# Final residual sum and second layer norm respread over PE, DVE and ACT, with new semaphores, PSUM operands and loop order

A Trainium2 kernel in raw Bass, reviewed for correctness before it was run.

## The reference

~~~python
import numpy as np
import jax
import jax.numpy as jnp
def _softmax(x, axis=-1):
    return jax.nn.softmax(x, axis=axis)
def _gelu(x):
    return jax.nn.gelu(x, approximate=True)
def _silu(x):
    return jax.nn.silu(x)
def _sigmoid(x):
    return jax.nn.sigmoid(x)
def _layernorm(x, axis=-1, eps=1e-05):
    m = jnp.mean(x, axis=axis, keepdims=True)
    v = jnp.var(x, axis=axis, keepdims=True)
    return (x - m) / jnp.sqrt(v + eps)
def _scatter_add(tgt, idx, src, axis=0):
    return tgt.at[idx].add(src)
def _segment_sum(src, seg, n):
    return jax.ops.segment_sum(src, seg, n)
kernel_name = 'mk_seq_postln_d1_jaxref_r8_aacaab'
def setup_inputs(seed: int=0):
    np.random.seed(seed)
    _w = jnp.asarray
    def _L0_attn_setup():
        import jax, jax.numpy as jnp
        import numpy as np
        NUM_HEADS = 16
        key = jax.random.key(seed)
        x = jax.random.normal(key, (4, 256, 128), dtype=jnp.float32)
        return {'x': x}
    _L0_attn_in = _L0_attn_setup()
    def _L0_ffn_setup():
        import jax, jax.numpy as jnp
        import numpy as np
        E, K, NG, TG = (64, 8, 8, 4)
        CAP = 128
        SCALE = 2.5
        def _route(x_flat, gate_weight, e_bias):
            T = x_flat.shape[0]
            logits = x_flat.astype(jnp.float32) @ gate_weight.astype(jnp.float32).T
            scores = jax.nn.sigmoid(logits)
            sfc = scores + e_bias[None, :]
            group_scores = jax.lax.top_k(sfc.reshape(T, NG, E // NG), 2)[0].sum(-1)
            _, gidx = jax.lax.top_k(group_scores, TG)
            gmask = jnp.zeros((T, NG), jnp.float32).at[jnp.arange(T)[:, None], gidx].set(1.0)
            smask = jnp.repeat(gmask, E // NG, axis=1)
            tmp = jnp.where(smask > 0, sfc, 0.0)
            _, topk_idx = jax.lax.top_k(tmp, K)
            topk_w = jnp.take_along_axis(scores, topk_idx, axis=1)
            topk_w = topk_w / (topk_w.sum(-1, keepdims=True) + 1e-20)
            return (topk_idx, topk_w * SCALE)
        def _moe_forward(hidden_states, gate_weight, e_bias, w1, w2, w3, shared_gate, shared_up, shared_down):
            B, S, H = hidden_states.shape
            T = B * S
            x = hidden_states.reshape(T, H)
            topk_idx, topk_w = _route(x, gate_weight, e_bias)
            Sk = T * K
            flat_e = topk_idx.reshape(-1)
            order = jnp.argsort(flat_e)
            sorted_e = flat_e[order]
            counts = jax.ops.segment_sum(jnp.ones((Sk,), jnp.int32), flat_e, num_segments=E)
            offsets = jnp.cumsum(counts) - counts
            pos = jnp.arange(Sk) - offsets[sorted_e]
            tok_sorted = x[order // K]
            xe = jnp.zeros((E, CAP, H), x.dtype).at[sorted_e, pos].set(tok_sorted, mode='drop')
            h = jax.nn.silu(jnp.einsum('ech,efh->ecf', xe, w1)) * jnp.einsum('ech,efh->ecf', xe, w3)
            ye = jnp.einsum('ecf,ehf->ech', h, w2)
            pos_c = jnp.minimum(pos, CAP - 1)
            vals = ye[sorted_e, pos_c]
            vals = jnp.where((pos < CAP)[:, None], vals, 0.0)
            flat_w = topk_w.reshape(-1)[order].astype(vals.dtype)
            flat_t = (jnp.arange(Sk) // K)[order]
            out = jax.ops.segment_sum(vals * flat_w[:, None], flat_t, num_segments=T)
            shared = jax.nn.silu(x @ shared_gate.T) * (x @ shared_up.T) @ shared_down.T
            return (out + shared).reshape(B, S, H)
        key = jax.random.key(seed)
        ks = jax.random.split(key, 9)
        B, S, H, F = (1, 256, 128, 64)
        bound = 1.0 / 32.0
        return {'hidden_states': jax.random.normal(ks[0], (B, S, H), jnp.float32), 'gate_weight': jax.random.uniform(ks[1], (E, H), jnp.float32, -bound, bound), 'e_bias': jnp.zeros((E,), jnp.float32), 'w1': jax.random.normal(ks[2], (E, F, H), jnp.float32) * 0.02, 'w2': jax.random.normal(ks[3], (E, H, F), jnp.float32) * 0.02, 'w3': jax.random.normal(ks[4], (E, F, H), jnp.float32) * 0.02, 'shared_gate': jax.random.normal(ks[5], (2 * F, H), jnp.float32) * 0.02, 'shared_up': jax.random.normal(ks[6], (2 * F, H), jnp.float32) * 0.02, 'shared_down': jax.random.normal(ks[7], (H, 2 * F), jnp.float32) * 0.02}
    _L0_ffn_in = _L0_ffn_setup()
    _d = {'L0_attn_x': _L0_attn_in['x'], 'L0_ffn_gate_weight': _L0_ffn_in['gate_weight'], 'L0_ffn_e_bias': _L0_ffn_in['e_bias'], 'L0_ffn_w1': _L0_ffn_in['w1'], 'L0_ffn_w2': _L0_ffn_in['w2'], 'L0_ffn_w3': _L0_ffn_in['w3'], 'L0_ffn_shared_gate': _L0_ffn_in['shared_gate'], 'L0_ffn_shared_up': _L0_ffn_in['shared_up'], 'L0_ffn_shared_down': _L0_ffn_in['shared_down']}
    _x0 = _d['L0_attn_x']
    _d['L0_attn_x'] = jax.random.normal(jax.random.fold_in(jax.random.key(seed), 1), (8, 512, 128), dtype=_x0.dtype)
    del _x0
    return _d
def reference(L0_attn_x, L0_ffn_gate_weight, L0_ffn_e_bias, L0_ffn_w1, L0_ffn_w2, L0_ffn_w3, L0_ffn_shared_gate, L0_ffn_shared_up, L0_ffn_shared_down):
    def _L0_attn_ref(x):
        import jax, jax.numpy as jnp
        import numpy as np
        NUM_HEADS = 16
        B, T, D = x.shape
        H = NUM_HEADS
        hd = D // H
        xh = x.reshape(B, T, H, hd)
        x_centered = xh - jnp.mean(xh, axis=1, keepdims=True)
        corr = jnp.einsum('bthd,bThd->bhtT', x_centered, x_centered)
        corr = jax.nn.softmax(corr, axis=-1)
        out = jnp.einsum('bhtT,bThd->bthd', corr, xh)
        return out.reshape(B, T, D)
    def _L0_ffn_ref(hidden_states, gate_weight, e_bias, w1, w2, w3, shared_gate, shared_up, shared_down):
        import jax, jax.numpy as jnp
        import numpy as np
        E, K, NG, TG = (64, 8, 8, 4)
        CAP = 128
        SCALE = 2.5
        def _route(x_flat, gate_weight, e_bias):
            T = x_flat.shape[0]
            logits = x_flat.astype(jnp.float32) @ gate_weight.astype(jnp.float32).T
            scores = jax.nn.sigmoid(logits)
            sfc = scores + e_bias[None, :]
            group_scores = jax.lax.top_k(sfc.reshape(T, NG, E // NG), 2)[0].sum(-1)
            _, gidx = jax.lax.top_k(group_scores, TG)
            gmask = jnp.zeros((T, NG), jnp.float32).at[jnp.arange(T)[:, None], gidx].set(1.0)
            smask = jnp.repeat(gmask, E // NG, axis=1)
            tmp = jnp.where(smask > 0, sfc, 0.0)
            _, topk_idx = jax.lax.top_k(tmp, K)
            topk_w = jnp.take_along_axis(scores, topk_idx, axis=1)
            topk_w = topk_w / (topk_w.sum(-1, keepdims=True) + 1e-20)
            return (topk_idx, topk_w * SCALE)
        def _moe_forward(hidden_states, gate_weight, e_bias, w1, w2, w3, shared_gate, shared_up, shared_down):
            B, S, H = hidden_states.shape
            T = B * S
            x = hidden_states.reshape(T, H)
            topk_idx, topk_w = _route(x, gate_weight, e_bias)
            Sk = T * K
            flat_e = topk_idx.reshape(-1)
            order = jnp.argsort(flat_e)
            sorted_e = flat_e[order]
            counts = jax.ops.segment_sum(jnp.ones((Sk,), jnp.int32), flat_e, num_segments=E)
            offsets = jnp.cumsum(counts) - counts
            pos = jnp.arange(Sk) - offsets[sorted_e]
            tok_sorted = x[order // K]
            xe = jnp.zeros((E, CAP, H), x.dtype).at[sorted_e, pos].set(tok_sorted, mode='drop')
            h = jax.nn.silu(jnp.einsum('ech,efh->ecf', xe, w1)) * jnp.einsum('ech,efh->ecf', xe, w3)
            ye = jnp.einsum('ecf,ehf->ech', h, w2)
            pos_c = jnp.minimum(pos, CAP - 1)
            vals = ye[sorted_e, pos_c]
            vals = jnp.where((pos < CAP)[:, None], vals, 0.0)
            flat_w = topk_w.reshape(-1)[order].astype(vals.dtype)
            flat_t = (jnp.arange(Sk) // K)[order]
            out = jax.ops.segment_sum(vals * flat_w[:, None], flat_t, num_segments=T)
            shared = jax.nn.silu(x @ shared_gate.T) * (x @ shared_up.T) @ shared_down.T
            return (out + shared).reshape(B, S, H)
        return _moe_forward(hidden_states, gate_weight, e_bias, w1, w2, w3, shared_gate, shared_up, shared_down)
    x = L0_attn_x
    x = _layernorm(x + _L0_attn_ref(x), axis=-1)
    x = _layernorm(x + _L0_ffn_ref(x, L0_ffn_gate_weight, L0_ffn_e_bias, L0_ffn_w1, L0_ffn_w2, L0_ffn_w3, L0_ffn_shared_gate, L0_ffn_shared_up, L0_ffn_shared_down), axis=-1)
    return x
_drawn_inputs = setup_inputs
def setup_inputs(seed=0):
    import zlib
    import numpy as np
    out = dict(_drawn_inputs(seed))
    spreads = {'L0_ffn_e_bias': (0.0, 0.8)}
    factors = {'L0_ffn_gate_weight': 8.0,
     'L0_ffn_w1': 8.0,
     'L0_ffn_w2': 8.0,
     'L0_ffn_w3': 8.0,
     'L0_ffn_shared_gate': 8.0,
     'L0_ffn_shared_up': 8.0,
     'L0_ffn_shared_down': 8.0}
    for name, (base, spread) in spreads.items():
        noise = np.random.default_rng([zlib.crc32(name.encode()), seed]).standard_normal(out[name].shape)
        drawn = base * np.exp(spread * noise) if base else spread * noise
        out[name] = jnp.asarray(drawn.astype(out[name].dtype))
    for name, factor in factors.items():
        out[name] = (out[name] * factor).astype(out[name].dtype)
    return out
~~~

## The kernel before

This version passed the check below.

Parts that the change does not touch are left out, as marked.

~~~python
from contextlib import ExitStack
import concourse.bass as bass
from concourse import mybir
ALU = mybir.AluOpType
ACT = mybir.ActivationFunctionType
AX = mybir.AxisListType
F32 = mybir.dt.float32
BF16 = mybir.dt.bfloat16
I32 = mybir.dt.int32
U32 = mybir.dt.uint32
P = 128
BATCHES, TOKENS, DIM = 8, 512, 128
HEADS = 16
HD = DIM // HEADS
TILES = TOKENS // P
VCOLS = HD + 1
PARTS = 3
ROWS = 6 * HD
HEAD_ROWS = 64
SHIFT_LIMIT = 60.0
EXPERTS, TOP, GROUPS, TOP_GROUPS = 64, 8, 8, 4
PER_GROUP = EXPERTS // GROUPS
CAP = 128
SLOTS = EXPERTS * CAP
FF = 64
SCALE = 2.5
NORM_EPS = 1e-5
ALL_TOKENS = BATCHES * TOKENS
REC = DIM + EXPERTS + 1
W_COL, TOK_COL = DIM, DIM + EXPERTS
SUMS = 4
ACC_ROWS = ALL_TOKENS + CAP
GROUP_OF = 4
STEPS = EXPERTS // GROUP_OF
BELOW_ALL = -1e30
LARGEST_LOG = 1e19
QUAD = 4
QUADS = HEADS // QUAD
UNITS = 2 * QUADS
SLOTS_PER_BATCH = 2 * UNITS
CHUNKS = 2 * HEADS
BANK = {"mean": 0, "lr0": 0, "lr1": 1, "xt": 0, "gate": 1, "logits": 0, "up": 0, "lr2": 1, "down": 0, "lr3": 1,
        "pos": 0, "lr4": 1, "totals": 0, "lr5": 1, "lr6": 0, "lr7": 1}
SLOT_OF = {"mean": 0, "lr0": 4, "lr1": 5, "xt": 5, "logits": 6, "gate": 6, "up": 7, "lr2": 9, "down": 9, "lr3": 11,
           "pos": 12, "lr4": 13, "totals": 13, "lr5": 14, "lr6": 15, "lr7": 15}
COPY_SLOT = {0: 7, 1: 10, 2: 14, 3: 2}
TURN_SLOT = {0: 8, 1: 10, 2: 14, 3: 2}
PREP_JOBS = ["mean"] + [f"lr{j}" for j in range(8)]
POST_JOBS = ["xt", "logits", "gate", "up", "down", "pos", "totals"]
WEIGHT_JOBS = EXPERTS // 4 + EXPERTS // 8
PHASES = {"prologue": ["mean"], "first": PREP_JOBS, "mid": list(SLOT_OF), "last": POST_JOBS, "epilogue": POST_JOBS}
RUNS = {"prologue": 1, "first": 1, "mid": BATCHES - 2, "last": 1, "epilogue": 1}
PREP_STEPS = ["high", "rest", "middle", "low", "r24", "r40", "l0", "l24", "l40",
              "square", "norms", "largest", "slow", "neg_small", "shift"]
POST_STEPS = (["y"] + [f"stats{i}" for i in range(4)] + [f"moments{i}" for i in range(4)]
              + ["veps", "r2", "vr2", "corr", "rstd"] + [f"x1_{i}" for i in range(4)]
              + ["g1", "s1", "scores", "sfc", "hi4", "lo4", "hi2", "t2", "u2", "lo2", "hi1", "t1", "u1",
                 "lo1", "gs", "ge", "gt", "geL", "beats", "rank", "keep", "tmp", "tmp0"]
              + [f"top{i}" for i in range(4)] + [f"rest{i}" for i in range(4)]
              + ["mask", "maskb", "wsel", "wsum", "wsum2", "wrec", "recw",
                 "kept", "room", "key"] + [f"slots{i}" for i in range(4)] + ["index"])
ACT_POST_STEPS = ["log", "rstd0", "exp_gate", "gate_log", "gate_sigmoid"]
SUM_STEPS = ["a01", "a23", "sum", "y"] + [f"stats{i}" for i in range(4)] + [f"moments{i}" for i in range(4)]
OUT_STEPS = ["veps", "r2", "vr2", "corr", "rstd"] + [f"out{i}" for i in range(4)]
def post_norm_block(nc, x, gate_w, e_bias, w1, w2, w3, s_gate, s_up, s_down, out):
    with ExitStack() as ctx:
        def sb(name, shape, dt=F32):
            return ctx.enter_context(nc.sbuf_tensor(name, shape, dt))
        def psum(name, shape, dt=F32):
            return ctx.enter_context(nc.psum_tensor(name, shape, dt))
        def sem(name):
            return ctx.enter_context(nc.semaphore(name))
        records = nc.dram_tensor("records", (SLOTS, REC), F32, kind="Internal").ap()
        sums = [nc.dram_tensor(f"sums{j}", (ACC_ROWS, DIM), F32, kind="Internal").ap() for j in range(SUMS)]
        ident = sb("ident", [P, P])
        ident_b = sb("ident_b", [P, P], BF16)
        mean_w = sb("mean_w", [P, P])
# ... lines 78 to 92 left out
        X = sb("X", [P, BATCHES * TILES * DIM])
        V = sb("V", [P, TILES, HEADS, VCOLS])
# ... lines 95 to 102 left out
        AK = sb("AK", [P, TILES, HEADS, HEAD_ROWS], BF16)
        AQ = sb("AQ", [P, TILES, HEADS, HEAD_ROWS], BF16)
        LR = sb("LR", [P, HEADS // 2, 2, TOKENS], BF16)
        E = sb("E", [P, 2, QUAD, 2, TOKENS])
        OT = sb("OT", [P, TOKENS])
        rden = sb("rden", [P, TILES, QUAD])
        O = sb("O", [P, TILES, DIM])
# ... lines 110 to 152 left out
        best = sb("best", [P, TILES, 8])
        index = sb("index", [P, TILES * 8], U32)
        rec = sb("rec", [P, TILES, REC])
        Z = sb("Z", [P, BATCHES * TILES * DIM])
        w2bd = E[:, :, :, :, :].rearrange("p a b c d -> p (a b c d)").rearrange("p (r c) -> p r c", c=2 * DIM)
        free_f32 = AK[:, :, :, :].rearrange("p a b c -> p (a b c)").bitcast(F32)
        slots_flat = X[:, 0:4 * GROUP_OF * REC]
        slots_in = X[:, 0:4 * GROUP_OF * REC].rearrange("p (s r) -> p s r", s=4)
        eh = X[:, 4 * GROUP_OF * REC:4 * GROUP_OF * REC + 2 * GROUP_OF * FF].rearrange(
            "p (s i f) -> p s i f", s=2, i=GROUP_OF)
        xeT = free_f32[:, 0:2 * GROUP_OF * CAP].rearrange("p (s c) -> p s c", s=2)
        h = free_f32[:, 8 * CAP:8 * CAP + 8 * FF].rearrange("p (s f) -> p s f", s=2)
        ehT = free_f32[:, 8 * CAP + 8 * FF:12 * CAP + 8 * FF].rearrange("p (s c) -> p s c", s=2)
        ye = centred[:, 0:2, :].rearrange("p s (i d) -> p s i d", i=GROUP_OF)
        weight = sb("weight", [P, 4, GROUP_OF])
        number = sb("number", [P, 4, GROUP_OF])
        target = sb("target", [P, 2, GROUP_OF], U32)
        last_y = [O, x1]
        last_stats = sb("last_stats", [P, 2, TILES, 6])
        last_moments = sb("last_moments", [P, 2, TILES, 2])
        last_log = sb("last_log", [P, 2, TILES])
        last_rstd0 = sb("last_rstd0", [P, 2, TILES])
        last_rstd = sb("last_rstd", [P, 2, TILES])
        sums_in = LR[:, :, :, :].rearrange("p a b c -> p (a b c)").bitcast(F32).rearrange("p (s t) -> p s t", s=8)
        normed = AQ[:, :, :, :].rearrange("p a b c -> p (a b c)").bitcast(F32).rearrange("p (s t) -> p s t", s=4)
        S = psum("S", [P, 4, 512])
        PV = [psum(f"PV{o}", [P, 512]) for o in range(2)]
        M = [psum(f"M{o}", [P, 512]) for o in range(2)]
        Mb = [m[:, :].bitcast(BF16) for m in M]
        setup = sem("setup")
        constants = sem("constants")
        x_loaded = sem("x_loaded")
        small_loaded = sem("small_loaded")
        small_turned = sem("small_turned")
        small_ready = sem("small_ready")
        weights_loaded = sem("weights_loaded")
# ... lines 189 to 217 left out
        x_copied = sem("x_copied")
        up_done = sem("up_done")
        exp_up = sem("exp_up")
        silu = sem("silu")
        sigmoid = sem("sigmoid")
        h_turned = sem("h_turned")
        h_copied = sem("h_copied")
        down_done = sem("down_done")
        weighted = sem("weighted")
        taken = sem("taken")
        added = [sem(f"added{j}") for j in range(SUMS)]
        parts_loaded = [sem(f"parts_loaded{j}") for j in range(2)]
        summed = sem("summed")
        normed_out = sem("normed_out")
        act_fin = sem("act_fin")
        stored = [sem(f"stored{j}") for j in range(2)]
        carrier = sem("carrier")
        block = ctx.enter_context(nc.Block())
        def wait(eng, s, value):
            if isinstance(value, int):
                if value > 0:
                    eng.wait_ge(s, value)
            else:
                eng.wait_ge(s, value)
                eng.sem_inc(carrier, 1)
        def jobs_before(phase, b, bank):
            n = 0
            for name, jobs in PHASES.items():
                here = sum(BANK[j] == bank for j in jobs)
                if name == phase:
                    return n + (here * (b - 1) if name == "mid" else 0)
                n += here * RUNS[name]
        def job(phase, b, name):
            bank = BANK[name]
            here = [j for j in PHASES[phase] if BANK[j] == bank]
            return bank, jobs_before(phase, b, bank) + here.index(name)
        epilogue_end = [jobs_before("epilogue", 0, o) + sum(BANK[j] == o for j in POST_JOBS) for o in range(2)]
        def prep_at(q, step):
            return q * len(PREP_STEPS) + PREP_STEPS.index(step) + 1
        def post_at(p, step):
            return p * len(POST_STEPS) + POST_STEPS.index(step) + 1
        def act_post_at(p, step):
            return p * len(ACT_POST_STEPS) + ACT_POST_STEPS.index(step) + 1
        def sum_at(q, step):
            return q * len(SUM_STEPS) + SUM_STEPS.index(step) + 1
        def out_at(q, step):
            return q * len(OUT_STEPS) + OUT_STEPS.index(step) + 1
        def tokens_of(t, q, i=0, n=TILES):
            return t[:, bass.ds(q * TILES * DIM + i * DIM, n * DIM)]
        def iterations(eng, body):
            body("first", 0)
            with eng.Fori(1, BATCHES - 1) as b:
                body("mid", b)
            body("last", BATCHES - 1)
        SETUP = 16
        @block.sync
        def _(sp):
            for q in range(BATCHES):
                if q > 0:
                    sp.wait_ge(x_loaded, 16 * q)
                sp.dma_start(tokens_of(X, q).rearrange("p (i d) -> p i d", i=TILES),
                             x[q].rearrange("(i p) d -> p i d", p=P)).then_inc(x_loaded, 16)
                if q == 0:
                    sp.dma_start(small_w[0:EXPERTS, 0, :], gate_w).then_inc(small_loaded, 16)
                    sp.dma_start(small_w[:, 1, :], s_gate).then_inc(small_loaded, 16)
                    sp.dma_start(small_w[:, 2, :], s_up).then_inc(small_loaded, 16)
                    sp.dma_start(small_w[:, 3, :], s_down).then_inc(small_loaded, 16)
                    sp.dma_start(bias[:, :], e_bias.rearrange("(a e) -> a e", a=1).to_broadcast([P, EXPERTS])
                                 ).then_inc(small_loaded, 16)
            sp.wait_ge(setup, SETUP)
            sp.wait_ge(small_ready, 3)
            sp.dma_start(records.rearrange("(e c) r -> c e r", c=CAP),
                         blank[:, :].unsqueeze(1).to_broadcast([P, EXPERTS, REC])).then_inc(records_blank, 16)
            for j in range(SUMS):
                sp.dma_start(sums[j].rearrange("(p r) d -> p r d", p=P),
                             blank[:, 0:DIM].unsqueeze(1).to_broadcast([P, ACC_ROWS // P, DIM])
                             ).then_inc(dram_blank, 16)
            sp.dma_start(w13[0:FF, :, :], w1.rearrange("e f h -> f e h")).then_inc(weights_loaded, 16)
            sp.dma_start(w13[FF:P, :, :], w3.rearrange("e f h -> f e h")).then_inc(weights_loaded, 16)
            sp.dma_start(w2n[:, :, :], w2.rearrange("e h f -> h e f")).then_inc(weights_loaded, 16)
            sp.wait_ge(scattered, 16 * BATCHES * TILES * TOP)
            def load_slots(s, u):
                if not isinstance(s, int) or s >= 4:
                    wait(sp, x_turned, s - 3)
                    wait(sp, taken, s - 3)
                if not isinstance(s, int) or s >= 1:
                    wait(sp, slots_loaded, 16 * s)
                sp.dma_start(slots_in[:, u, :].rearrange("p (i r) -> p i r", i=GROUP_OF),
                             records[bass.ds(s * GROUP_OF * CAP, GROUP_OF * CAP), :].rearrange("(i c) r -> c i r", c=CAP)
                             ).then_inc(slots_loaded, 16)
            for s in range(4):
                load_slots(s, s)
            with sp.Fori(1, STEPS // 4) as r:
                for u in range(4):
                    load_slots(4 * r + u, u)
            for j in range(SUMS):
                sp.wait_ge(added[j], 16 * STEPS)
            def load_parts(q, u):
                if not isinstance(q, int) or q >= 2:
                    wait(sp, summed, sum_at(q - 2, "a23"))
                for j in range(SUMS):
                    sp.dma_start(sums_in[:, SUMS * u + j, :].rearrange("p (i d) -> p i d", i=TILES),
                                 sums[j][bass.ds(q * TOKENS, TOKENS), :].rearrange("(i p) d -> p i d", p=P)
                                 ).then_inc(parts_loaded[u], 16)
            def store(q, u):
                wait(sp, normed_out, out_at(q, "out3"))
                sp.dma_start(out[bass.ds(q, 1)].rearrange("a (i p) d -> p (a i) d", p=P),
                             normed[:, u, :].rearrange("p (i d) -> p i d", i=TILES)).then_inc(stored[u], 16)
            load_parts(0, 0)
            load_parts(1, 1)
            with sp.Fori(0, BATCHES // 2 - 1) as r:
                for u in range(2):
                    load_parts(2 * r + 2 + u, u)
                    store(2 * r + u, u)
            for u in range(2):
                store(BATCHES - 2 + u, u)
            for u in range(2):
                sp.wait_ge(stored[u], 16 * BATCHES // 2)
        @block.gpsimd
        def _(pool):
            def fill(t, value):
                nc.gpsimd.memset(t, value).then_inc(setup, 1)
            fill(mean_w[:, :], 1.0 / TOKENS)
            fill(ident[:, :], 0.0)
            fill(ident_b[:, :], 0.0)
            fill(ones_b[:, :], 1.0)
# ... lines 344 to 367 left out
            def scatter(p):
                wait(pool, post, post_at(p, "x1_3"))
                nc.gpsimd.tensor_copy(rec[:, :, 0:DIM], x1[:, :, :]).then_inc(record, 1)
                nc.gpsimd.tensor_copy(rec[:, :, TOK_COL], token[:, :]).then_inc(record, 1)
                wait(pool, record, 3 * p + 3)
                nc.gpsimd.tensor_scalar(token[:, :], token[:, :], float(TOKENS), None, ALU.add).then_inc(record, 1)
                wait(pool, record, 3 * p + 4)
                wait(pool, post, post_at(p, "index"))
                for i in range(TILES):
                    for k in range(TOP):
# ... lines 378 to 393 left out
            scatter(BATCHES - 1)
            pool.wait_ge(dram_blank, 16 * SUMS)
            def add_rows(s, u):
                wait(pool, weighted, s + 1)
                for j in range(SUMS):
                    if not isinstance(s, int) or s >= 1:
                        wait(pool, added[j], 16 * s)
                    pool.indirect_dma_start(
                        sums[j], bass.IndirectOffsetOnAxis(ap=target[:, u, j:j + 1], axis=0),
                        ye[:, u, j, :], None, bounds_check=ACC_ROWS - 1, oob_is_err=True,
                        compute_op=ALU.add).then_inc(added[j], 16)
            for s in range(2):
                add_rows(s, s)
# ... lines 407 to 410 left out
        def _(pe):
# ... lines 412 to 427 left out
            def turn(phase, b, q, j):
# ... lines 429 to 431 left out
                turn_into(Mb[m], j).then_inc(written[m], 1)
            def xt(phase, b, p):
                wait(pe, post, post_at(p, "x1_3"))
                m = begin(phase, b, "xt")
# ... lines 436 to 438 left out
            def xt_copied(phase, b):
                bank, n = job(phase, b, "xt")
                wait(pe, read[bank], n + 1)
            def gate(phase, b, p):
                m = begin(phase, b, "gate")
                pe.matmul(M[m][:, :], small_T[:, 1, :], x1T[:, :], start=True, stop=True).then_inc(written[m], 1)
# ... lines 445 to 632 left out
            def step(s, u):
                whole = not isinstance(s, int)
                if whole or s < STEPS:
                    turn_x(s, u)
# ... lines 637 to 639 left out
                    turn_h(s - 2, u - 2)
                if whole or 0 <= s - 3 < STEPS:
                    if whole or s - 3 >= 2:
                        wait(pe, weighted, s - 4)
                    down_step(s - 3, u - 3)
            for s in range(8):
                step(s, s)
            with pe.Fori(2, STEPS // 4) as r:
                for u in range(4):
                    step(4 * r + u, u + 4)
            for s in range(STEPS, STEPS + 3):
                step(s, s)
        @block.scalar
        def _(act):
            def norm_start(p):
                wait(act, post, post_at(p, "moments3"))
                nc.scalar.activation(log_v[:, :], moments[:, :, 1], ACT.Ln, bias=eps[:, :]).then_inc(act_post, 1)
                wait(act, act_post, act_post_at(p, "log"))
                nc.scalar.activation(rstd0[:, :], log_v[:, :], ACT.Exp, scale=-0.5).then_inc(act_post, 1)
            def copy_x1T(phase, b):
                bank, n = job(phase, b, "xt")
                wait(act, written[bank], n + 1)
                nc.scalar.copy(x1T[:, :], M[bank][:, :]).then_inc(read[bank], 1)
            def gate_sigmoid(p):
                wait(act, post, post_at(p, "g1"))
                nc.scalar.activation(eg[:, :], sg[:, :], ACT.Ln).then_inc(act_post, 1)
                wait(act, act_post, act_post_at(p, "gate_log"))
                nc.scalar.activation(eg[:, :], eg[:, :], ACT.Exp, scale=-1.0).then_inc(act_post, 1)
            def exp_gate(phase, b, p):
                bank, n = job(phase, b, "gate")
                wait(act, written[bank], n + 1)
                nc.scalar.activation(eg[:, :], M[bank][:, :], ACT.Exp, scale=-1.0).then_inc(act_post, 1)
            def exp_logits(phase, b, p):
                bank, n = job(phase, b, "logits")
# ... lines 674 to 684 left out
            def batch(phase, b):
                wait(act, prep, prep_at(b, "shift"))
                for slot in range(SLOTS_PER_BATCH):
                    u = slot // 2
                    for i in range(2 * (slot % 2), 2 * (slot % 2) + 2):
                        n = QUAD * u + i
                        if i == 0 and (u >= 2 or not isinstance(b, int) or b > 0):
                            wait(act, unit_weighed, b * UNITS + u - 1)
                        wait(act, scored, b * CHUNKS + n + 1)
                        nc.scalar.activation(E[:, u % 2, 2 * (i // 2):2 * (i // 2) + 2, i % 2, :], S[:, 2 * (n % 2):2 * (n % 2) + 2, :], ACT.Exp,
                                             bias=shift[:, bass.ds(b, 1)]).then_inc(exp_done, 1)
                        if i % 2 == 0:
                            for g in range(QUADS - 1):
                                if slot == COPY_SLOT[g]:
                                    copy_quad(b, g)
                            if slot == COPY_SLOT[QUADS - 1] and phase != "first":
                                copy_quad(b - 1, QUADS - 1)
                    if slot == 0:
                        wait(act, x_loaded, 16 * (b + 1))
                        if not isinstance(b, int) or b > 0:
                            wait(act, unit_weighed, b * UNITS - 1)
                        build_v(b, 0, HEADS - QUAD)
                    if slot == 2:
                        wait(act, unit_weighed, b * UNITS)
                        build_v(b, HEADS - QUAD, HEADS)
                    if phase != "first":
                        if slot == SLOT_OF["gate"]:
                            exp_logits(phase, b, b - 1)
                            exp_gate(phase, b, b - 1)
                        if slot == SLOT_OF["xt"]:
                            copy_x1T(phase, b)
                        if slot == 3:
                            norm_start(b - 1)
                        if slot == SLOT_OF["gate"] + 1:
                            gate_sigmoid(b - 1)
            nc.scalar.preload_act_table_set("natural_log_exp_and_others")
            act.wait_ge(setup, SETUP)
            act.wait_ge(banks_clear, 2)
            for j in range(1, HEADS // 2, 2):
                act.wait_ge(first_turned, j + 1)
                nc.scalar.copy(LR[:, j, :, :].rearrange("p a t -> p (a t)"), S[:, j % 4, :].bitcast(BF16)
                               ).then_inc(first_taken[1], 1)
            iterations(act, batch)
            copy_quad(BATCHES - 1, QUADS - 1)
            norm_start(BATCHES - 1)
            copy_x1T("epilogue", BATCHES)
# ... lines 731 to 733 left out
            for n in range(1, WEIGHT_JOBS, 2):
# ... lines 735 to 738 left out
                else:
# ... lines 740 to 742 left out
                    nc.scalar.copy(w2bd[0:FF, r:r + 4, 0:DIM], src[0:FF, :, :])
                    nc.scalar.copy(w2bd[FF:P, r:r + 4, DIM:2 * DIM], src[FF:P, :, :]).then_inc(read[1], 1)
            def copy_x(s, u):
                wait(act, x_turned, s + 1)
# ... lines 747 to 749 left out
            def exp_step(s, u):
# ... lines 751 to 754 left out
                nc.scalar.activation(e, S[:, 2 + u % 2, :].rearrange("p (i c) -> p i c", i=GROUP_OF)[:, :, 0:FF],
                                     ACT.Exp, scale=-1.0).then_inc(exp_up, 1)
            def sigmoid_step(s, u):
                e = eh[:, u % 2, :, :]
                wait(act, silu, 3 * s + 1)
                nc.scalar.activation(e, e, ACT.Ln).then_inc(sigmoid, 1)
                wait(act, sigmoid, 2 * s + 1)
                nc.scalar.activation(e, e, ACT.Exp, scale=-1.0).then_inc(sigmoid, 1)
            def step(s, u):
                whole = not isinstance(s, int)
                if whole or s < STEPS:
                    copy_x(s, u)
                if whole or 0 <= s - 1 < STEPS:
                    exp_step(s - 1, u - 1)
                    sigmoid_step(s - 1, u - 1)
            step(0, 0)
            step(1, 1)
            with act.Fori(1, STEPS // 2) as r:
                for u in range(2):
                    step(2 * r + u, u + 2)
            step(STEPS, STEPS)
            def last_norm(q, u):
                wait(act, summed, sum_at(q, "moments3"))
                nc.scalar.activation(last_log[:, u, :], last_moments[:, u, :, 1], ACT.Ln, bias=eps[:, :]).then_inc(act_fin, 1)
                wait(act, act_fin, 2 * q + 1)
                nc.scalar.activation(last_rstd0[:, u, :], last_log[:, u, :], ACT.Exp, scale=-0.5).then_inc(act_fin, 1)
            with act.Fori(0, BATCHES // 2) as r:
                for u in range(2):
                    last_norm(2 * r + u, u)
        @block.vector
        def _(dve):
            v = nc.vector
            def refine(step, after, ready, moments, rstd0, rstd):
                step("veps", v.tensor_scalar(veps[:, :], moments[:, :, 1], NORM_EPS, None, ALU.add))
                ready()
                step("r2", v.tensor_tensor(r2[:, :], rstd0, rstd0, ALU.mult))
                after("r2")
                step("vr2", v.tensor_tensor(r2[:, :], r2[:, :], veps[:, :], ALU.mult))
                after("vr2")
                step("corr", v.tensor_scalar(r2[:, :], r2[:, :], -0.5, 1.5, ALU.mult, ALU.add))
                after("corr")
                step("rstd", v.tensor_tensor(rstd, r2[:, :], rstd0, ALU.mult))
                after("rstd")
            def moments_of(step, after, y, stats, moments):
                for i in range(TILES):
                    step(f"stats{i}", v.bn_stats(stats[:, i, :], y[:, i, :]))
                for i in range(TILES):
                    after(f"stats{i}")
                    step(f"moments{i}", v.bn_aggr(moments[:, i, :], stats[:, i, :]))
            def leave(b, g):
# ... lines 805 to 810 left out
                v.tensor_tensor(dst, src[:, :, :, 0:HD], rden[:, :, :].unsqueeze(3).to_broadcast([P, TILES, QUAD, HD]),
                                ALU.mult).then_inc(pv_read, 1)
            def row_maxima(b):
                flag = dve.value_load(slow_flag[0:1, bass.ds(b, 1)], min_val=0, max_val=1)
                with dve.If(flag > 0):
# ... lines 816 to 821 left out
                    for k in range(PARTS):
# ... lines 823 to 825 left out
                        if k < PARTS - 1:
                            v.tensor_tensor(row_rest[:, :, :], left_over[:, :, :], col, ALU.subtract).then_inc(row_parts, 1)
                            wait(dve, row_parts, b * 6 + 2 * k + 2)
                            left_over = row_rest
# ... lines 830 to 839 left out
            def prep_parts(phase, b, q, step, after):
# ... lines 841 to 843 left out
                v.tensor_tensor(xc[:, :].rearrange("p (i d) -> p i d", i=TILES),
                                tokens_of(X, q).rearrange("p (i d) -> p i d", i=TILES),
                                M[bank][:, 0:DIM].unsqueeze(1).to_broadcast([P, TILES, DIM]),
                                ALU.subtract).then_inc(read[bank], 1)
                wait(dve, read[bank], n + 1)
                x3 = xc[:, :].rearrange("p (g d) -> p g d", d=HD)
# ... lines 850 to 863 left out
            def prep_rows(step, after):
                after("low")
                def repeat(part, times):
                    return operand(AQ, part * HD, (part + 1) * HD).unsqueeze(2).to_broadcast(
                        [P, TILES * HEADS, times, HD])
# ... lines 869 to 886 left out
            class Steps:
# ... lines 888 to 893 left out
                def after(self, name):
                    wait(dve, self.s, self.base + self.names.index(name) + 1)
            def post_norm(p, t):
                t.step("y", v.tensor_tensor(O[:, :, :].rearrange("p i d -> p (i d)"), O[:, :, :].rearrange("p i d -> p (i d)"),
# ... lines 898 to 911 left out
            def post_shared_h(phase, b, p, t):
                wait(dve, act_post, act_post_at(p, "gate_sigmoid"))
                bank, n = job(phase, b, "gate")
                v.tensor_tensor(sg[:, :], M[bank][:, :], eg[:, :], ALU.mult).then_inc(read[bank], 1)
                wait(dve, read[bank], n + 1)
                bank, n = job(phase, b, "up")
                wait(dve, written[bank], n + 1)
                v.tensor_tensor(hT[:, :], M[bank][:, :], sg[:, :], ALU.mult).then_inc(read[bank], 1)
            def post_scores(phase, b, p, t):
                bank, n = job(phase, b, "logits")
# ... lines 922 to 998 left out
            def post_pos(phase, b, p, t):
# ... lines 1000 to 1002 left out
                v.tensor_tensor(ie(pos), M[bank][:, 0:TILES * EXPERTS].rearrange("p (i e) -> p i e", i=TILES),
                                count[:, :].unsqueeze(1).to_broadcast([P, TILES, EXPERTS]), ALU.add).then_inc(read[bank], 1)
                wait(dve, read[bank], n + 1)
                t.step("kept", v.scalar_tensor_tensor(kept[:, :], pos[:, :], float(CAP), mask[:, :], ALU.is_lt, ALU.mult))
# ... lines 1007 to 1016 left out
            def post_totals(phase, b, p):
                bank, n = job(phase, b, "totals")
                wait(dve, written[bank], n + 1)
                v.tensor_tensor(count[:, :], M[bank][:, 0:EXPERTS], count[:, :], ALU.add).then_inc(read[bank], 1)
            def batch(phase, b):
                p, q = b - 1, b + 1
# ... lines 1023 to 1112 left out
            for n in range(0, WEIGHT_JOBS, 2):
# ... lines 1114 to 1117 left out
                else:
                    r = 4 * (n - EXPERTS // 4)
                    v.tensor_copy(w2bd[0:FF, r:r + 4, 0:DIM], src[0:FF, :, :])
                    v.tensor_copy(w2bd[FF:P, r:r + 4, DIM:2 * DIM], src[FF:P, :, :]).then_inc(read[0], 1)
            def add_one(s, u):
                e = eh[:, u % 2, :, :]
                wait(dve, exp_up, s + 1)
                v.tensor_scalar(e, e, LARGEST_LOG, 1.0, ALU.min, ALU.add).then_inc(silu, 1)
            def silu_step(s, u):
                up_ = S[:, 2 + u % 2, :].rearrange("p (i c) -> p i c", i=GROUP_OF)
                e = eh[:, u % 2, :, :]
                wait(dve, sigmoid, 2 * s + 2)
                if not isinstance(s, int) or s >= 2:
                    wait(dve, h_turned, s - 1)
                v.tensor_tensor(e, up_[:, :, 0:FF], e, ALU.mult).then_inc(silu, 1)
                wait(dve, silu, 3 * s + 2)
                v.tensor_tensor(h[:, u % 2, :].rearrange("p (i f) -> p i f", i=GROUP_OF), up_[:, :, FF:2 * FF], e,
                                ALU.mult).then_inc(silu, 1)
            def copy_h(s, u):
                wait(dve, h_turned, s + 1)
# ... lines 1138 to 1147 left out
            def weigh_step(s, u):
# ... lines 1149 to 1154 left out
                for i in range(GROUP_OF):
                    last = v.tensor_scalar(ye[:, u % 2, i, :], M[u % 2][:, i * DIM:(i + 1) * DIM],
                                           weight[:, u % 4, i:i + 1], None, ALU.mult)
                last.then_inc(weighted, 1)
            def step(s, u):
                whole = not isinstance(s, int)
                if whole or s < STEPS:
                    take_weights(s, u)
# ... lines 1163 to 1165 left out
                    copy_h(s - 2, u - 2)
                if whole or 0 <= s - 3 < STEPS:
                    weigh_step(s - 3, u - 3)
                if whole or 0 <= s - 1 < STEPS:
                    silu_step(s - 1, u - 1)
            for s in range(8):
                step(s, s)
            with dve.Fori(2, STEPS // 4) as r:
                for u in range(4):
                    step(4 * r + u, u + 4)
            for s in range(STEPS, STEPS + 3):
                step(s, s)
            def last_sum(q, even, u):
                t = Steps(summed, SUM_STEPS, q * len(SUM_STEPS))
                wait(dve, parts_loaded[u], 8 * even * SUMS + 16 * SUMS)
                if not isinstance(q, int) or q > 0:
                    wait(dve, summed, sum_at(q - 1, "y"))
                a, c, y = square, rest, last_y[u]
                t.step("a01", v.tensor_tensor(a[:, :], sums_in[:, SUMS * u, :], sums_in[:, SUMS * u + 1, :], ALU.add))
                t.step("a23", v.tensor_tensor(c[:, :], sums_in[:, SUMS * u + 2, :], sums_in[:, SUMS * u + 3, :], ALU.add))
                t.after("a23")
                t.step("sum", v.tensor_tensor(a[:, :], a[:, :], c[:, :], ALU.add))
                t.after("sum")
                if not isinstance(q, int) or q > 1:
                    wait(dve, normed_out, out_at(q - 2, "out3"))
                t.step("y", v.tensor_tensor(y[:, :, :].rearrange("p i d -> p (i d)"), a[:, :], tokens_of(Z, q), ALU.add))
                t.after("y")
                moments_of(t.step, t.after, y, last_stats[:, u], last_moments[:, u])
            def last_out(q, even, u):
                t = Steps(normed_out, OUT_STEPS, q * len(OUT_STEPS))
                wait(dve, summed, sum_at(q, "moments3"))
                if not isinstance(q, int) or q > 0:
                    wait(dve, normed_out, out_at(q - 1, "rstd"))
                refine(t.step, t.after, lambda: wait(dve, act_fin, 2 * q + 2), last_moments[:, u], last_rstd0[:, u, :],
                       last_rstd[:, u, :])
                if not isinstance(even, int) or even > 0:
                    wait(dve, stored[u], 8 * even)
                for i in range(TILES):
                    t.step(f"out{i}", v.tensor_scalar(normed[:, u, i * DIM:(i + 1) * DIM], last_y[u][:, i, :],
                                                      last_moments[:, u, i, 0:1], last_rstd[:, u, i:i + 1],
                                                      ALU.subtract, ALU.mult))
            last_sum(0, 0, 0)
            last_sum(1, 0, 1)
            last_out(0, 0, 0)
            last_sum(2, 2, 0)
            last_out(1, 0, 1)
            with dve.Fori(1, BATCHES // 2 - 1) as r:
                last_sum(2 * r + 1, 2 * r, 1)
                last_out(2 * r, 2 * r, 0)
                last_sum(2 * r + 2, 2 * r + 2, 0)
                last_out(2 * r + 1, 2 * r, 1)
            last_sum(BATCHES - 1, BATCHES - 2, 1)
            last_out(BATCHES - 2, BATCHES - 2, 0)
            last_out(BATCHES - 1, BATCHES - 2, 1)
_INS = ["L0_attn_x", "L0_ffn_gate_weight", "L0_ffn_e_bias", "L0_ffn_w1", "L0_ffn_w2", "L0_ffn_w3",
        "L0_ffn_shared_gate", "L0_ffn_shared_up", "L0_ffn_shared_down"]
def kernel(**inputs):
    import numpy as np
    import concourse.bacc as bacc
    from concourse.bass_utils import run_bass_kernel_spmd
    nc = bacc.Bacc("TRN2", target_bir_lowering=False, num_devices=1)
    arrays, args = {}, []
    for name in _INS:
        a = np.ascontiguousarray(inputs[name])
        arrays[f"{name}_dram"] = a
        args.append(nc.dram_tensor(f"{name}_dram", a.shape, mybir.dt.from_np(a.dtype), kind="ExternalInput").ap())
    args.append(nc.dram_tensor("out_dram", (BATCHES, TOKENS, DIM), F32, kind="ExternalOutput").ap())
    post_norm_block(nc, *args)
    return run_bass_kernel_spmd(nc, [arrays], core_ids=[0]).results[0]["out_dram"]
~~~

## The change

The closing stage adds four partial expert sums and the shared/residual rows `Z`, then layer-normalises each batch. The change takes most of that work off the Vector engine. DVE adds only the first two partials, PE accumulates that half sum, the other two partials and `Z` into a PSUM bank through identity matmuls, DVE measures moments from PSUM, and ACT writes the result as `y * rstd - mean * rstd`. Two slots, chosen by batch parity, pipeline the engines, and four ACT slot numbers get names with their values unchanged.

~~~diff
--- before.py
+++ after.py
@@ -42,8 +42,9 @@
 BANK = {"mean": 0, "lr0": 0, "lr1": 1, "xt": 0, "gate": 1, "logits": 0, "up": 0, "lr2": 1, "down": 0, "lr3": 1,
         "pos": 0, "lr4": 1, "totals": 0, "lr5": 1, "lr6": 0, "lr7": 1}
 SLOT_OF = {"mean": 0, "lr0": 4, "lr1": 5, "xt": 5, "logits": 6, "gate": 6, "up": 7, "lr2": 9, "down": 9, "lr3": 11,
            "pos": 12, "lr4": 13, "totals": 13, "lr5": 14, "lr6": 15, "lr7": 15}
+NORM_SLOT, X1T_SLOT, EXP_SLOT, SIGMOID_SLOT = 3, 5, 6, 7
 COPY_SLOT = {0: 7, 1: 10, 2: 14, 3: 2}
 TURN_SLOT = {0: 8, 1: 10, 2: 14, 3: 2}
 PREP_JOBS = ["mean"] + [f"lr{j}" for j in range(8)]
 POST_JOBS = ["xt", "logits", "gate", "up", "down", "pos", "totals"]
@@ -59,10 +60,10 @@
               + [f"top{i}" for i in range(4)] + [f"rest{i}" for i in range(4)]
               + ["mask", "maskb", "wsel", "wsum", "wsum2", "wrec", "recw",
                  "kept", "room", "key"] + [f"slots{i}" for i in range(4)] + ["index"])
 ACT_POST_STEPS = ["log", "rstd0", "exp_gate", "gate_log", "gate_sigmoid"]
-SUM_STEPS = ["a01", "a23", "sum", "y"] + [f"stats{i}" for i in range(4)] + [f"moments{i}" for i in range(4)]
-OUT_STEPS = ["veps", "r2", "vr2", "corr", "rstd"] + [f"out{i}" for i in range(4)]
+MOMENT_STEPS = [f"stats{i}" for i in range(4)] + [f"moments{i}" for i in range(4)]
+SCALE_STEPS = ["veps", "r2", "vr2", "corr", "rstd", "offset"]
 def post_norm_block(nc, x, gate_w, e_bias, w1, w2, w3, s_gate, s_up, s_down, out):
     with ExitStack() as ctx:
         def sb(name, shape, dt=F32):
             return ctx.enter_context(nc.sbuf_tensor(name, shape, dt))
@@ -166,14 +167,15 @@
         ye = centred[:, 0:2, :].rearrange("p s (i d) -> p s i d", i=GROUP_OF)
         weight = sb("weight", [P, 4, GROUP_OF])
         number = sb("number", [P, 4, GROUP_OF])
         target = sb("target", [P, 2, GROUP_OF], U32)
-        last_y = [O, x1]
+        half_sum = centred[:, 1:3, :]
         last_stats = sb("last_stats", [P, 2, TILES, 6])
         last_moments = sb("last_moments", [P, 2, TILES, 2])
         last_log = sb("last_log", [P, 2, TILES])
         last_rstd0 = sb("last_rstd0", [P, 2, TILES])
         last_rstd = sb("last_rstd", [P, 2, TILES])
+        last_offset = sb("last_offset", [P, 2, TILES])
         sums_in = LR[:, :, :, :].rearrange("p a b c -> p (a b c)").bitcast(F32).rearrange("p (s t) -> p s t", s=8)
         normed = AQ[:, :, :, :].rearrange("p a b c -> p (a b c)").bitcast(F32).rearrange("p (s t) -> p s t", s=4)
         S = psum("S", [P, 4, 512])
         PV = [psum(f"PV{o}", [P, 512]) for o in range(2)]
@@ -226,10 +228,13 @@
         weighted = sem("weighted")
         taken = sem("taken")
         added = [sem(f"added{j}") for j in range(SUMS)]
         parts_loaded = [sem(f"parts_loaded{j}") for j in range(2)]
+        half_summed = sem("half_summed")
         summed = sem("summed")
-        normed_out = sem("normed_out")
+        last_measured = sem("last_measured")
+        last_scaled = sem("last_scaled")
+        normed_done = sem("normed_done")
         act_fin = sem("act_fin")
         stored = [sem(f"stored{j}") for j in range(2)]
         carrier = sem("carrier")
         block = ctx.enter_context(nc.Block())
@@ -257,12 +262,12 @@
         def post_at(p, step):
             return p * len(POST_STEPS) + POST_STEPS.index(step) + 1
         def act_post_at(p, step):
             return p * len(ACT_POST_STEPS) + ACT_POST_STEPS.index(step) + 1
-        def sum_at(q, step):
-            return q * len(SUM_STEPS) + SUM_STEPS.index(step) + 1
-        def out_at(q, step):
-            return q * len(OUT_STEPS) + OUT_STEPS.index(step) + 1
+        def moment_at(q, step):
+            return q * len(MOMENT_STEPS) + MOMENT_STEPS.index(step) + 1
+        def scale_at(q, step):
+            return q * len(SCALE_STEPS) + SCALE_STEPS.index(step) + 1
         def tokens_of(t, q, i=0, n=TILES):
             return t[:, bass.ds(q * TILES * DIM + i * DIM, n * DIM)]
         def iterations(eng, body):
             body("first", 0)
@@ -313,15 +318,15 @@
             for j in range(SUMS):
                 sp.wait_ge(added[j], 16 * STEPS)
             def load_parts(q, u):
                 if not isinstance(q, int) or q >= 2:
-                    wait(sp, summed, sum_at(q - 2, "a23"))
+                    wait(sp, summed, q - 1)
                 for j in range(SUMS):
                     sp.dma_start(sums_in[:, SUMS * u + j, :].rearrange("p (i d) -> p i d", i=TILES),
                                  sums[j][bass.ds(q * TOKENS, TOKENS), :].rearrange("(i p) d -> p i d", p=P)
                                  ).then_inc(parts_loaded[u], 16)
             def store(q, u):
-                wait(sp, normed_out, out_at(q, "out3"))
+                wait(sp, normed_done, q + 1)
                 sp.dma_start(out[bass.ds(q, 1)].rearrange("a (i p) d -> p (a i) d", p=P),
                              normed[:, u, :].rearrange("p (i d) -> p i d", i=TILES)).then_inc(stored[u], 16)
             load_parts(0, 0)
             load_parts(1, 1)
@@ -648,8 +653,21 @@
                 for u in range(4):
                     step(4 * r + u, u + 4)
             for s in range(STEPS, STEPS + 3):
                 step(s, s)
+            def last_sum(q, u):
+                wait(pe, half_summed, q + 1)
+                if not isinstance(q, int) or q >= 2:
+                    wait(pe, normed_done, q - 1)
+                for n, part in enumerate((half_sum[:, u, :], sums_in[:, SUMS * u + 2, :], sums_in[:, SUMS * u + 3, :],
+                                          tokens_of(Z, q))):
+                    mm = pe.matmul(S[:, u, :], ident[:, :], part, start=n == 0, stop=n == 3)
+                mm.then_inc(summed, 1)
+            for u in range(2):
+                last_sum(u, u)
+            with pe.Fori(1, BATCHES // 2) as r:
+                for u in range(2):
+                    last_sum(2 * r + u, u)
         @block.scalar
         def _(act):
             def norm_start(p):
                 wait(act, post, post_at(p, "moments3"))
@@ -707,16 +725,16 @@
                     if slot == 2:
                         wait(act, unit_weighed, b * UNITS)
                         build_v(b, HEADS - QUAD, HEADS)
                     if phase != "first":
-                        if slot == SLOT_OF["gate"]:
+                        if slot == EXP_SLOT:
                             exp_logits(phase, b, b - 1)
                             exp_gate(phase, b, b - 1)
-                        if slot == SLOT_OF["xt"]:
+                        if slot == X1T_SLOT:
                             copy_x1T(phase, b)
-                        if slot == 3:
+                        if slot == NORM_SLOT:
                             norm_start(b - 1)
-                        if slot == SLOT_OF["gate"] + 1:
+                        if slot == SIGMOID_SLOT:
                             gate_sigmoid(b - 1)
             nc.scalar.preload_act_table_set("natural_log_exp_and_others")
             act.wait_ge(setup, SETUP)
             act.wait_ge(banks_clear, 2)
@@ -772,16 +790,35 @@
             with act.Fori(1, STEPS // 2) as r:
                 for u in range(2):
                     step(2 * r + u, u + 2)
             step(STEPS, STEPS)
-            def last_norm(q, u):
-                wait(act, summed, sum_at(q, "moments3"))
+            def last_rsqrt(q, u):
+                wait(act, last_measured, moment_at(q, "moments3"))
                 nc.scalar.activation(last_log[:, u, :], last_moments[:, u, :, 1], ACT.Ln, bias=eps[:, :]).then_inc(act_fin, 1)
                 wait(act, act_fin, 2 * q + 1)
                 nc.scalar.activation(last_rstd0[:, u, :], last_log[:, u, :], ACT.Exp, scale=-0.5).then_inc(act_fin, 1)
-            with act.Fori(0, BATCHES // 2) as r:
-                for u in range(2):
-                    last_norm(2 * r + u, u)
+            def last_out(q, even, u):
+                wait(act, last_scaled, scale_at(q, "offset"))
+                if not isinstance(even, int) or even > 0:
+                    wait(act, stored[u], 8 * even)
+                for i in range(TILES):
+                    last = nc.scalar.activation(normed[:, u, i * DIM:(i + 1) * DIM], S[:, u, i * DIM:(i + 1) * DIM],
+                                                ACT.Identity, bias=last_offset[:, u, i:i + 1],
+                                                scale=last_rstd[:, u, i:i + 1])
+                last.then_inc(normed_done, 1)
+            last_rsqrt(0, 0)
+            last_rsqrt(1, 1)
+            last_out(0, 0, 0)
+            last_rsqrt(2, 0)
+            last_out(1, 0, 1)
+            with act.Fori(1, BATCHES // 2 - 1) as r:
+                last_rsqrt(2 * r + 1, 1)
+                last_out(2 * r, 2 * r, 0)
+                last_rsqrt(2 * r + 2, 0)
+                last_out(2 * r + 1, 2 * r, 1)
+            last_rsqrt(BATCHES - 1, 1)
+            for u in range(2):
+                last_out(BATCHES - 2 + u, BATCHES - 2, u)
         @block.vector
         def _(dve):
             v = nc.vector
             def refine(step, after, ready, moments, rstd0, rstd):
@@ -1174,50 +1211,45 @@
                 for u in range(4):
                     step(4 * r + u, u + 4)
             for s in range(STEPS, STEPS + 3):
                 step(s, s)
-            def last_sum(q, even, u):
-                t = Steps(summed, SUM_STEPS, q * len(SUM_STEPS))
+            def half(q, even, u):
                 wait(dve, parts_loaded[u], 8 * even * SUMS + 16 * SUMS)
-                if not isinstance(q, int) or q > 0:
-                    wait(dve, summed, sum_at(q - 1, "y"))
-                a, c, y = square, rest, last_y[u]
-                t.step("a01", v.tensor_tensor(a[:, :], sums_in[:, SUMS * u, :], sums_in[:, SUMS * u + 1, :], ALU.add))
-                t.step("a23", v.tensor_tensor(c[:, :], sums_in[:, SUMS * u + 2, :], sums_in[:, SUMS * u + 3, :], ALU.add))
-                t.after("a23")
-                t.step("sum", v.tensor_tensor(a[:, :], a[:, :], c[:, :], ALU.add))
-                t.after("sum")
-                if not isinstance(q, int) or q > 1:
-                    wait(dve, normed_out, out_at(q - 2, "out3"))
-                t.step("y", v.tensor_tensor(y[:, :, :].rearrange("p i d -> p (i d)"), a[:, :], tokens_of(Z, q), ALU.add))
-                t.after("y")
-                moments_of(t.step, t.after, y, last_stats[:, u], last_moments[:, u])
-            def last_out(q, even, u):
-                t = Steps(normed_out, OUT_STEPS, q * len(OUT_STEPS))
-                wait(dve, summed, sum_at(q, "moments3"))
-                if not isinstance(q, int) or q > 0:
-                    wait(dve, normed_out, out_at(q - 1, "rstd"))
+                if not isinstance(q, int) or q >= 2:
+                    wait(dve, summed, q - 1)
+                v.tensor_tensor(half_sum[:, u, :], sums_in[:, SUMS * u, :], sums_in[:, SUMS * u + 1, :], ALU.add
+                                ).then_inc(half_summed, 1)
+            def measure(q, u):
+                t = Steps(last_measured, MOMENT_STEPS, q * len(MOMENT_STEPS))
+                wait(dve, summed, q + 1)
+                moments_of(t.step, t.after, S[:, u, :].rearrange("p (i d) -> p i d", i=TILES), last_stats[:, u],
+                           last_moments[:, u])
+            def scales(q, u):
+                t = Steps(last_scaled, SCALE_STEPS, q * len(SCALE_STEPS))
+                wait(dve, last_measured, moment_at(q, "moments3"))
+                if not isinstance(q, int) or q >= 1:
+                    wait(dve, last_scaled, scale_at(q - 1, "offset"))
+                if not isinstance(q, int) or q >= 2:
+                    wait(dve, normed_done, q - 1)
                 refine(t.step, t.after, lambda: wait(dve, act_fin, 2 * q + 2), last_moments[:, u], last_rstd0[:, u, :],
                        last_rstd[:, u, :])
-                if not isinstance(even, int) or even > 0:
-                    wait(dve, stored[u], 8 * even)
-                for i in range(TILES):
-                    t.step(f"out{i}", v.tensor_scalar(normed[:, u, i * DIM:(i + 1) * DIM], last_y[u][:, i, :],
-                                                      last_moments[:, u, i, 0:1], last_rstd[:, u, i:i + 1],
-                                                      ALU.subtract, ALU.mult))
-            last_sum(0, 0, 0)
-            last_sum(1, 0, 1)
-            last_out(0, 0, 0)
-            last_sum(2, 2, 0)
-            last_out(1, 0, 1)
+                t.step("offset", v.scalar_tensor_tensor(last_offset[:, u, :], last_moments[:, u, :, 0], -1.0,
+                                                        last_rstd[:, u, :], ALU.mult, ALU.mult))
+            half(0, 0, 0)
+            half(1, 0, 1)
+            measure(0, 0)
+            for u in range(2):
+                half(2 + u, 2, u)
+                measure(1 + u, 1 - u)
+                scales(u, u)
             with dve.Fori(1, BATCHES // 2 - 1) as r:
-                last_sum(2 * r + 1, 2 * r, 1)
-                last_out(2 * r, 2 * r, 0)
-                last_sum(2 * r + 2, 2 * r + 2, 0)
-                last_out(2 * r + 1, 2 * r, 1)
-            last_sum(BATCHES - 1, BATCHES - 2, 1)
-            last_out(BATCHES - 2, BATCHES - 2, 0)
-            last_out(BATCHES - 1, BATCHES - 2, 1)
+                for u in range(2):
+                    half(2 * r + 2 + u, 2 * r + 2, u)
+                    measure(2 * r + 1 + u, 1 - u)
+                    scales(2 * r + u, u)
+            measure(BATCHES - 1, 1)
+            for u in range(2):
+                scales(BATCHES - 2 + u, u)
 _INS = ["L0_attn_x", "L0_ffn_gate_weight", "L0_ffn_e_bias", "L0_ffn_w1", "L0_ffn_w2", "L0_ffn_w3",
         "L0_ffn_shared_gate", "L0_ffn_shared_up", "L0_ffn_shared_down"]
 def kernel(**inputs):
     import numpy as np
~~~

## The check

The check is the build for the chip, then a run in the instruction-level simulator with its race detector on. The run must end, and the outputs must be finite and agree with the reference within bounds. The ways it can end:

A. it passes
B. a data race: two accesses to the same memory (SBUF, PSUM or DRAM) that nothing orders, a PSUM bank conflict among them
C. a semaphore race: a wait that different increments can meet, or an increment or clear that is not ordered with a wait and can change what the wait sees
D. deadlock or hang: instructions wait on each other for ever, whether the build finds the cycle, the simulator stops, or the run times out
E. NaN or inf turns up in an output or on the way
F. wrong values: finite, but they differ from the reference by more than the check allows
G. a read of memory that was never written or still holds another tile's data, or an access out of bounds
H. the build refuses the kernel: no space, an operand or instruction that the hardware rules do not allow, or a check of the builder such as low-precision accumulation
I. the chip stops the program with an error

## The review, before the run

**PSUM banks `S[:, 0]` and `S[:, 1]`.** PE writes bank `u` in `last_sum`, DVE reads it in `measure`, and ACT reads it in `last_out`. PE to DVE is ordered by `wait(dve, summed, q + 1)`. DVE to ACT runs through `last_measured`, `scales` and `wait(act, last_scaled, scale_at(q, "offset"))`. ACT back to PE is `wait(pe, normed_done, q - 1)`, so batch q overwrites only after `last_out(q-2)`. The same bank never has two engines on it, so the collision described in the Trainium skill's PSUM page is closed. The accumulation group is one bank wide, with `start=n == 0` and `stop=n == 3`. For batches 0 and 1, earlier expert-phase users of these banks precede `weighted`, `added`, `parts_loaded` and `half_summed`.

**`half_sum` over `centred[:, 1:3]`.** Slot 0 overlaps `ye[:, 1]`, the source of the last scatter DMAs. SP loads parts only after `sp.wait_ge(added[j], 16 * STEPS)` for all j, and `half(0)` waits for those loads. Reuse waits `summed >= q - 1`, which means `last_sum(q-2)` is done. The declaration of `centred` is not shown. The slice `0:2` for `ye` suggests at least three rows, and its use as an fp32 DMA-add source suggests F32.

**`sums_in`.** PE now reads parts 2 and 3 without waiting on `parts_loaded` itself. DVE waited for `8 * even * SUMS + 16 * SUMS` (64, 128, 192, 256) before `half_summed`, so the order is transitive. The reload of batch q waits `summed >= q - 1`, covering both the DVE and PE reads.

**Small tiles.**
- `measure(q)` overwrites `last_moments[:, u]`, which the `offset` step of q-2 reads. `summed >= q+1` needs `normed_done >= q-1`, which needs `offset(q-2)`.
- `last_rstd` and `last_offset` wait for `normed_done >= q-1` before being rewritten.
- `veps` and `r2` wait for `offset(q-1)`.
- `last_log` and `last_rstd0` are covered because `measure(q)` follows `scales(q-2)`, which waited `act_fin`.

**`normed` and stores.** ACT waits `stored[u] >= 8 * even`, which is 16 for batches 2 and 3. The store waits `normed_done >= q+1`. That increment is on the last of four in-order activations, as `weighted` already does on DVE.

**Deadlock trace.**
- DVE runs h0 h1 m0 h2 m1 s0 h3 m2 s1, then h4 m3 s2 h5 m4 s3, then h6 m5 s4 h7 m6 s5, then m7 s6 s7.
- ACT runs r0 r1 o0 r2 o1, then r3 o2 r4 o3, then r5 o4 r6 o5, then r7 o6 o7.
- SP issues load 3 after store 0. h3 therefore needs o0, which needs r1 (m1) and s0, all earlier on DVE.
- m2 needs PE sum 2, which needs o0.
- h4 needs store 1, hence o1, r2 (m2) and s1, all earlier.
- h7 needs store 4, hence o4, r5 (m5) and s4, all earlier.
- m7 needs o5, r6 (m6) and s5, all earlier. No cycle appears.

**Counts.** Eight `summed`, `half_summed` and `normed_done`; 64 `last_measured`; 48 `last_scaled`; 16 `act_fin`. Each has one producing engine, so no wait is ambiguous. Final `stored[u]` is 64.

**Operands and numerics.** The matmul is fp32 identity by `[128, 512]`, one full bank. `bn_stats` reads PSUM, which DVE may do. `scalar_tensor_tensor` gives `mean * -1 * rstd`. `scale` and `bias` are `[P, 1]` pointers, which the skill's ScalarE page allows; it also lists identity as a filler in every table set, so the preloaded set should serve. The rewritten affine form costs little precision with a modest mean.

**Renamed slots.** 3, 5, 6 and 7 equal the former expressions.

**Space.** `last_offset` adds 32 bytes per partition, and the semaphores grow by three.

The least trusted place is the PE `last_sum` chain together with the unseen shape of `centred`. The waits that are visible all close.

Chances: A 88%, B 4%, C 1%, D 2%, E 0.5%, F 1.5%, G 1%, H 1.5%, I 0.5%.

Forecast: A

## The result

The version passed the check.

## Which parts matter

Each of these was run through the same check:

- the change without its part at lines 652 to 718 (from `@block.scalar`) of the kernel before: deadlocked ("DeadlockException: Deadlock detected! / simulate(): machine quiescent with 25 timeline(s) still parked — deadlock: /   core 0 I-201: parked on SemWait { wait: SyncWait { sync_type: semaphore, id: 156, ant_name: Some("summed"), wait_mode: sem_ge_reg, wait_value: None, wait_reg: Some("SP_tmp_198") }, receive_overhead_ns: 0 }")

## Why

The run passed with the race detector on, so the ordering below held under the check. Only one part was left out in a run, so the other slips described are reasoned from the code and not run.

**The producer of `summed`.** In the new scheme only `mm.then_inc(summed, 1)` on PE raises `summed`. The run without the part at lines 652 to 718 loses the PE `last_sum` and the renamed slot tests. The renamed tests have the same values (3, 5, 6, 7), so they cannot explain the outcome.

On SP the waiter comes after `load_parts(0, 0)` and `load_parts(1, 1)`, in the first trip of the loop. There `load_parts(2, 0)` executes `wait(sp, summed, q - 1)`, which asks for 1. The increment that would have met it belongs on PE, after the expert steps, and no longer exists. The message shows a `sem_ge_reg` wait on `summed` with register `SP_tmp_198`, which matches this loop wait. This is a missing increment and not a cycle. The message counts 25 parked timelines and prints one. By the code, DVE would also stop, in `measure(0)` or earlier.

**PSUM bank `S[:, u, :]`.**
- PE fills it, and DVE reads it after `wait(dve, summed, q + 1)`.
- ACT reads it after `wait(act, last_scaled, scale_at(q, "offset"))`, which follows the moments.
- PE refills it only after `wait(pe, normed_done, q - 1)`. For batch 2 that is 1, so batch 0 has left the bank. Asking for one less would let PE overwrite the bank while ACT may still read it (not run); DVE's reads of the bank in `measure(q-2)` finish before `half(q)` is issued, and PE waits for `half(q)`.
- The flags `start=n == 0, stop=n == 3` make one group of four matmuls in one bank.

**`sums_in` and `half_sum`.** Parts 2 and 3 are now read by PE. The SP reload of a slot therefore cannot wait only for the DVE add. `wait(sp, summed, q - 1)` waits for the whole PE group of batch q-2, which itself follows the DVE half. Waiting on `half_summed` there would free parts 2 and 3 while PE may still read them (not run). `half` uses the same threshold before rewriting `half_sum`.

**Scale and offset tiles.** `scales` waits for `normed_done` at q-1 before rewriting `last_rstd` and `last_offset`. It also waits for the previous `offset`, which protects the shared `veps` and `r2`. `refine` ends with `after("rstd")`, so `offset` reads a finished `last_rstd`.

**Output slots.** `wait(act, stored[u], 8 * even)` asks for 16, 32 and 48 before batches 2/3, 4/5 and 6/7, one store of 16 per earlier batch of that slot. `normed_done` rises once per batch, on the fourth of four activations of one engine.

**Loop order.** `half(3)` needs load 3, which SP issues after store 0. Store 0 needs `last_out(0)`, which ACT issues after `last_rsqrt(1)`. DVE does `measure(1)` and `scales(0)` before `half(3)`, so the chain closes. Moving `half(3)` ahead of `measure(1)` would leave SP, ACT and DVE waiting in a ring (not run).

**Numbers.** `y * rstd + (mean * -1 * rstd)` equals the old `(y - mean) * rstd` up to rounding, and the outputs stayed within bounds.

The evidence does not show the writer of `Z` or the declaration of `centred`. It also does not show which of the new waits are indispensable, since only the loss of the producer was tried.

## On a chip

No chip run is shown, so the result on silicon remains open. The Trainium skill's PSUM page says two engines on one bank and quadrant at once raise an error and can corrupt data, so the PE, DVE and ACT hand-offs on `S` must hold under real timing, which the simulator does not prove.

## The review in hindsight

The forecast of A was right. The deciding steps were following each bank and slot back to its reuse wait, and the interleaved DVE, ACT and SP trace that ended in "No cycle appears". The review also counted eight increments of `summed`, the semaphore whose missing increments parked SP in the run with the part left out.

One reason can be spelled out. It says `last_log` and `last_rstd0` are covered because `measure(q)` follows `scales(q-2)`, which "waited `act_fin`". That wait shows ACT has finished reading `last_log` and writing `last_rstd0`. It does not show that DVE has finished reading `last_rstd0`. The cover for that is that `measure(q)` follows `scales(q-2)` on DVE, and ACT's `last_rsqrt(q)` waits for `last_measured`; `after("rstd")` at the end of `refine`, and the chain from `normed_done`, which the review used for the neighbouring tiles, cover it too.

The new PE read of `tokens_of(Z, q)` was not closed at all. DVE read those rows before and PE reads them now. The visible link is `wait(pe, half_summed, q + 1)`, which orders PE after earlier DVE work; whether that covers `Z` depends on its writer, which is not shown.

## What to carry to other kernels

When a stage moves to another engine, find every instruction that now raises each semaphore and check every waiter against them. With the PE sum left out, SP parked on `summed` because nothing else raised it. When a buffer gains a second reader, check that its reuse wait covers the completion of every reader. Trace the interleaved loop order of all engines and the DMA queue trip by trip before ruling out a ring.
